# A change to a kernel

A Trainium2 kernel in Tile for eight cores. Each change is traced through the code before it is run; then its result is given, and at the end why.

## The inputs

From the reference program:

~~~python
kernel_name = 'mk_xattn_ffn_d1_seqx_r8_006601'
~~~

The reference program's inputs, by name, type and shape, before any split over the cores:

~~~text
x: bfloat16 [16, 128, 256]
ctx_1024: bfloat16 [16, 128, 128]
fside_BxSx2_0: bfloat16 [16, 128, 2]
L0_xattn_Wq: bfloat16 [256, 256]
L0_xattn_Wkv: bfloat16 [128, 512]
L0_xattn_Wout: bfloat16 [256, 256]
L0_xattn_bout: bfloat16 [256]
L0_ffn_gate_w: bfloat16 [32, 256]
L0_ffn_w_gate_up: bfloat16 [32, 256, 352]
L0_ffn_w_down: bfloat16 [32, 176, 256]
L0_ffn_ws_gate_up: bfloat16 [256, 704]
L0_ffn_ws_down: bfloat16 [352, 256]
~~~

## The kernel

This version passes the check below. Parts that the changes do not touch are left out, as marked.

~~~python
import numpy as np
import concourse.bass as bass
from concourse import mybir
F32 = mybir.dt.float32
BF = mybir.dt.bfloat16
I32 = mybir.dt.int32
AL = mybir.AluOpType
AF = mybir.ActivationFunctionType
AX = mybir.AxisListType
EN = mybir.EngineType
GROUPS = [list(range(8))]
P = 128
EPS = 1e-5
MAGIC = 12582912.0
SCALE = float(1 / np.sqrt(8.0))
BOUND = float(75.0 * np.sqrt(8.0))
def input_shard_spec():
    return {}
FLAG_AT = 0.5
def _bf16_bits(a):
    import ml_dtypes
    return np.asarray(a, dtype=np.float32).astype(ml_dtypes.bfloat16)
def _constants():
# ... lines 24 to 35 left out
    frq = np.tile([1.0, 0.01], (P, 1))
# ... lines 37 to 44 left out
def kernel(tc, ins, outs):
# ... lines 46 to 57 left out
    V, S, G, T = nc.vector, nc.scalar, nc.gpsimd, nc.tensor
# ... lines 59 to 64 left out
    ):
        def mm(shape=(P, 512), dt=F32):
            return pmm.tile(list(shape), dt, tag="mm", name="mmt")
        def st(shape=(P, 512), dt=F32):
            return pst.tile(list(shape), dt, tag="st", name="stt")
        def sb(shape, dt, name):
            return cp.tile(list(shape), dt, name=name)
        def slow_path():
# ... lines 73 to 105 left out
            def norm_rows(src, dst):
                V.bn_stats(s6[:], src)
                V.bn_aggr(mv[:], s6[:])
                V.tensor_scalar(ve[:], mv[:, 1:2], EPS, None, AL.add)
                G.tensor_tensor(rs[:], ve[:], epsn[:], AL.pow)
                V.tensor_scalar(dst, src, mv[:, 0:1], rs[:], AL.subtract, AL.mult)
            def transpose2(dst, src):
                p = mm((P, 2, P))
                for c in range(2):
                    T.transpose(p[:, c, :], src[:, c * P:(c + 1) * P], idf[:])
                V.tensor_copy(dst, p[:])
            with tc.For_i(0, 16, 1) as i:
# ... lines 118 to 152 left out
                po = pfin.tile([P, 512], F32, tag="fin", name="z_o")
# ... lines 154 to 251 left out
        with tc.manual_schedule(engines={EN.PE, EN.Activation, EN.DVE, EN.Pool, EN.SP}):
# ... lines 253 to 256 left out
            def own(dst, src, b):
                nc.sync.dma_start(out=dst[:, b, :], in_=src[:, b, bass.ds(pid, 1), :].rearrange("s e d -> s (e d)"))
# ... lines 259 to 275 left out
            br = sb((1, 256), BF, "br")
# ... lines 277 to 279 left out
            NL = cl.shape[1]
# ... lines 281 to 298 left out
            warm = sb((P, 512), BF, "warm")
# ... lines 300 to 306 left out
            vaug = sb((P, 2, 32, 9), BF, "vaug")
# ... lines 308 to 310 left out
            dm = sb((1, 1), F32, "dm")
            S.activation(dm[:], warm[0:1, 0:1], AF.Sin)
            ft = [pfin.tile([P, 512], F32, tag="fin", name="warmps"), True]
            def fill(n, w=128, to=None):
                t, flag = (to, True) if to is not None else ft
                for _ in range(n):
                    T.matmul(t[:, 512 - w:512], lhsT=warm[:, 0:128], rhs=warm[:, 0:w], start=flag, stop=flag)
            fill(8, 512)
            wqsw, wksw = sb((P, 2, 256), BF, "wqsw"), sb((P, 256), BF, "wksw")
            def pairswap(ap):
                return ap.rearrange("p (a two) -> p a two", two=2)[:, :, ::-1]
            def pairs(ap):
                return ap.rearrange("p (a two) -> p a two", two=2)
            m4f = sb((P, 4, P), BF, "m4f")
            G.tensor_copy(m4f[:], m4.unsqueeze(2).broadcast_to([P, 4, P]))
            G.tensor_copy(pairs(wqsw[:].rearrange("p c d -> p (c d)")), pairswap(wqt[:].rearrange("p c d -> p (c d)")))
            G.tensor_copy(pairs(wksw[:]), pairswap(wkvt[:, 0:256]))
            idf = sb((P, P), F32, "idf")
            G.tensor_copy(idf[:], idb)
            arg = sb((P, 2, 2, 2, 2), F32, "arg")
            argf = arg[:].rearrange("p c b a f -> p (c b a f)")
# ... lines 332 to 335 left out
            xT, ctT, mv1, rs1, ctab = [None] * 2, [None] * 2, [None] * 2, [None] * 2, [None] * 2
            pks, pqs, x2ps, x2s, rs2 = [None] * 2, [None] * 2, [None] * 2, [None] * 2, [None] * 2
            x2n = [sb((P, 256), BF, f"x2n{b}") for b in range(2)]
            wt_ = [sb((P, 32, P), BF, f"wt{b}") for b in range(2)]
            def stats1(src, name):
                s6 = sb((P, 6), F32, name + "s")
                V.bn_stats(s6[:], src)
                mv = sb((P, 2), F32, name + "m")
                V.bn_aggr(mv[:], s6[:])
                ve = sb((P, 1), F32, name + "v")
                V.tensor_scalar(ve[:], mv[:, 1:2], EPS, None, AL.add)
                rs = sb((P, 1), F32, name + "r")
                G.tensor_tensor(rs[:], ve[:], epsn[:], AL.pow)
                return mv, rs
            def transposed(src, n, name, pool):
                pt = pool((P, n, P), BF)
                for c in range(n):
                    T.transpose(pt[:, c, :], src[:, c * P:(c + 1) * P], idb)
                r = sb((P, n, P), BF, name)
                S.activation(r[:], pt[:], AF.Copy)
                return r
            def rowsT(w, n, name, pool):
                p1 = pool((n, P), BF)
                T.transpose(p1[:], w[:], idb)
                t1 = sb((n, P), BF, name)
                S.activation(t1[:], p1[:], AF.Copy)
                return t1
            def kproj(b, pk):
                for h in range(2):
                    for c, w in enumerate((wkvt, wksw)):
                        T.matmul(pk[:, (h * 2 + c) * P:(h * 2 + c + 1) * P], lhsT=w[:, h * P:(h + 1) * P], rhs=ctT[b][:, 0, :], start=True, stop=True)
                pks[b] = pk
            def vproj(b, pool):
                pv = pool((P, 256))
                T.matmul(pv[:], lhsT=ctT[b][:, 0, :], rhs=wkvt[:, 256:512], start=True, stop=True)
                S.activation(vaug[:, b, :, 0:8], pv[:].rearrange("p (h d) -> p h d", d=8), AF.Copy)
            def qproj_x(b, pool):
                pq = pool()
                for h in range(2):
                    for s, w in enumerate((wqt, wqsw)):
                        for c in range(2):
                            T.matmul(pq[:, (h * 2 + s) * P:(h * 2 + s + 1) * P], lhsT=w[:, c, h * P:(h + 1) * P], rhs=xT[b][:, c, :], start=(h + s + c) == 0, stop=False)
                pqs[b] = pq
            def qproj_m(b, t1):
                for h in range(2):
                    for s in range(2):
                        T.matmul(pqs[b][:, (h * 2 + s) * P:(h * 2 + s + 1) * P], lhsT=nch[32:34, s * 256 + h * P:s * 256 + (h + 1) * P], rhs=t1[32:34, :], start=False, stop=h + s == 2)
            def table(t1, b, pool, name):
                p2 = pool((P, 2, P))
                for c in range(2):
                    T.matmul(p2[:, c, :], lhsT=cxt[:, b, c, :], rhs=t1[0:32, :], start=True, stop=True)
                r = sb((P, 2, P), F32, name)
                S.activation(r[:], p2[:], AF.Copy)
                return r
            def qsplit(b):
                w = sb((P, 34), BF, f"qw{b}")
                V.tensor_copy(w[:, 32:33], mv1[b][:, 0:1])
                V.tensor_tensor(w[:, 33:34], mv1[b][:, 0:1], w[:, 32:33], AL.subtract)
                V.tensor_scalar(w[:, 0:16], cs[:], rs1[b][:], None, AL.mult)
                V.scalar_tensor_tensor(w[:, 16:32], cs[:], rs1[b][:], w[:, 0:16], AL.mult, AL.subtract)
                return w
            def rope_mul(ps, tab, h):
                tt = wp.tile([P, 2, P], F32, tag="ropet", name="ropet")
                V.tensor_tensor(tt[:], ps[:, h * 256:(h + 1) * 256].rearrange("p (c t) -> p c t", c=2), tab[:], AL.mult)
                return tt
            def rope_add(tt, h, dst, E=V):
                E.tensor_tensor(dst[:, h, :], tt[:, 0], tt[:, 1], AL.add)
            def low_part(E, tt, hi, lo, f32, h):
                E.tensor_tensor(f32[:, h, :], tt[:, 0], tt[:, 1], AL.add)
                E.tensor_tensor(lo[:, h, :], f32[:, h, :], hi[:, h, :], AL.subtract)
            def mask_heads(E, dst, src, h):
                E.tensor_tensor(dst[:, h], src[:, h, :].unsqueeze(1).broadcast_to([P, 4, P]), m4f[:], AL.mult)
            kx, qx = sb((P, 4), F32, "kx"), sb((P, 4), F32, "qx")
            def absmax(dst, b, src):
                V.tensor_reduce(dst[:, b * 2:b * 2 + 2], src[:], AX.X, AL.max, apply_absolute_value=True)
            def terms(b):
                return [(km[b], qs[b])] + ([(km[b], qls[b]), (kml[b], qs[b])] if b == 0 else [])
            def score(b, h, tile, i, n, j):
                kk, qq = terms(b)[n]
                T.matmul(tile[:, j * P:(j + 1) * P], lhsT=kk[32 * i:32 * i + 32, h, j, :], rhs=qq[32 * i:32 * i + 32, h, :], start=n == 0 and j == 0, stop=n == len(terms(b)) - 1 and j == 3, tile_position=(32 * i, 0))
            def scores_par(b, h):
                sts = [st() for _ in range(4)]
                for n in range(len(terms(b))):
                    for j in range(4):
                        for i in range(4):
                            score(b, h, sts[i], i, n, j)
                return sts
            def scores_pair(b, h, i0):
                sts = [st() for _ in range(2)]
                for n in range(len(terms(b))):
                    for j in range(4):
                        for i in range(2):
                            score(b, h, sts[i], i0 + i, n, j)
                return sts
            def exp1(b, h, i, tile):
                hh = h * 16 + i * 4
                S.activation(wt_[b][:, hh:hh + 4, :].rearrange("p h t -> p (h t)"), tile[:], AF.Exp, scale=SCALE)
            ops_, ats, recs, atTs = [None] * 2, [None] * 2, [None] * 2, [None] * 2
            def pv_mm(b, h, rng):
                for i in rng:
                    for j in range(4):
                        hd = h * 16 + i * 4 + j
                        T.matmul(ops_[b][:, hd, :], lhsT=wt_[b][:, hd, :], rhs=vaug[:, b, hd, :], start=True, stop=True)
            def norm(b, h):
                hs = slice(h * 16, h * 16 + 16)
                V.reciprocal(recs[b][:, hs], ops_[b][:, hs, 8])
                V.tensor_tensor(ats[b][:, hs, :], ops_[b][:, hs, 0:8], recs[b][:, hs].unsqueeze(2).broadcast_to([P, 16, 8]), AL.mult)
            def att_alloc(b):
                dt = F32 if b == 0 else BF
                ops_[b] = mm((P, 32, 9))
                ats[b], recs[b], atTs[b] = sb((P, 32, 8), dt, f"at{b}"), sb((P, 32), F32, f"rec{b}"), sb((P, 2, P), BF, f"atT{b}")
            def at_T(b, h, pool=None):
                pt = (pool or mm)((P, P), F32 if b == 0 else BF)
                T.transpose(pt[:], ats[b][:, h * 16:h * 16 + 16, :].rearrange("p h d -> p (h d)"), idf[:] if b == 0 else idb)
                return pt
            def x2_base(b, pa, first):
                T.matmul(pa, lhsT=idb, rhs=xt[:, b, :], start=first, stop=False)
                T.matmul(pa, lhsT=onesb[0:1, :], rhs=br[:], start=False, stop=False)
                x2ps[b] = pa
            def x2_att(b, h):
                T.matmul(x2ps[b], lhsT=atTs[b][:, h, :], rhs=woutt[:, h, :], start=False, stop=h == 1)
            sac = [sb((88, 4, P), BF, f"sac{b}") for b in range(2)]
            def shared_up(xTn, half, tile):
                for n, off in enumerate((0, 352)):
                    for f in range(2):
                        for c in range(2):
                            o = off + (half * 2 + f) * 88
                            T.matmul(tile[0:88, (n * 2 + f) * P:(n * 2 + f + 1) * P], lhsT=wsgut[:, c, o:o + 88], rhs=xTn[:, c, :], start=c == 0, stop=c == 1)
            def shared_tanh(b, half, tile):
                th = sb((88, 256), F32, f"sth{b}{half}")
                S.activation(th[:], tile[0:88, 0:256], AF.Tanh, scale=0.5)
                return th
            def shared_act(b, half, tile, th):
                V.scalar_tensor_tensor(th[:], th[:], 1.0, tile[0:88, 0:256], AL.add, AL.mult)
                V.scalar_tensor_tensor(sac[b][:, half * 2:half * 2 + 2, :].rearrange("p f t -> p (f t)"), th[:], 0.5, tile[0:88, 256:512], AL.mult, AL.mult)
            def shared_down(b, fin, first):
                for f in range(4):
                    T.matmul(fin, lhsT=sac[b][:, f, :], rhs=wsdnt[:, f, :], start=(f == 0 and first), stop=f == 3)
            V.tensor_tensor(arg[:, 1], pos[:].unsqueeze(3).broadcast_to([P, 2, 2, 2]), frq.unsqueeze(1).unsqueeze(1).broadcast_to([P, 2, 2, 2]), AL.mult)
            V.tensor_scalar(arg[:, 0], arg[:, 1], float(np.pi / 2), None, AL.add)
            V.tensor_scalar(rn[:], argf, float(1 / (2 * np.pi)), MAGIC, AL.mult, AL.add)
            V.tensor_scalar(rn[:], rn[:], MAGIC, float(2 * np.pi), AL.subtract, AL.mult)
            V.tensor_tensor(rn[:], argf, rn[:], AL.subtract)
            V.tensor_scalar(rn[:], rn[:], 3.1415925, -3.1415925, AL.min, AL.max)
            pc = st((34, 256))
            for c in range(2):
                T.matmul(pc[:], lhsT=onesb[:, 0:34], rhs=wqt[:, c, :], start=c == 0, stop=c == 1)
            S.activation(nch[32:34, 0:256], pc[32:34], AF.Copy, scale=-1.0)
            xT[0] = transposed(xt[:, 0, :], 2, "xT0", st)
            S.activation(cs[:], rn[:], AF.Sin)
            mv1[0], rs1[0] = stats1(xt[:, 0, :], "ln10")
            ktw = sb((P, 32), BF, "ktw")
            V.tensor_copy(ktw[:, 0:16], cs[:])
            V.tensor_tensor(ktw[:, 16:32], cs[:], ktw[:, 0:16], AL.subtract)
            ctT[0] = transposed(ct[:, 0, :], 1, "ctT0", st)
            pk0 = mm()
            qproj_x(0, mm)
            kt = rowsT(ktw, 32, "ktT", st)
            kproj(0, pk0)
            gtT, gtm = sb((P, 2, 32), BF, "gtT"), sb((P, 2, 32), BF, "gtm")
            pgt = st((P, 2, 32), BF)
            ktab0 = table(kt, 0, st, "ktab0")
            for c in range(2):
                T.transpose(pgt[:, c, :], gt[:, c * P:(c + 1) * P], idb[0:32, 0:32])
            S.activation(pairs(nch[32:34, 256:512]), pairswap(pc[32:34]), AF.Copy, scale=-1.0)
            qw0 = qsplit(0)
            fill(2, 256)
            kh0, k32, kl0 = sb((P, 2, P), BF, "kh0"), sb((P, 2, P), F32, "k32"), sb((P, 2, P), BF, "kl0")
            km[0], kml[0] = sb((P, 2, 4, P), BF, "km0"), sb((P, 2, 4, P), BF, "kml0")
            kmx[0] = kh0
            qt0 = rowsT(qw0, 34, "qtT0", st)
            S.activation(gtT[:], pgt[:], AF.Copy)
            S.activation(gtm[:], pgt[:], AF.Copy, scale=-1.0 / 256)
            qproj_m(0, qt0)
            tk0 = rope_mul(pks[0], ktab0, 0)
            tk1 = rope_mul(pks[0], ktab0, 1)
            rope_add(tk0, 0, kh0)
            low_part(G, tk0, kh0, kl0, k32, 0)
            mask_heads(G, kml[0], kl0, 0)
            qtab0 = table(qt0, 0, mm, "qtab0")
            ctT[1] = transposed(ct[:, 1, :], 1, "ctT1", st)
            ktab1 = table(kt, 1, st, "ktab1")
            xT[1] = transposed(xt[:, 1, :], 2, "xT1", st)
            S.activation(dm[:], warm[0:1, 0:1], AF.Exp)
            qh0, q32, ql0 = sb((P, 2, P), BF, "qh0"), sb((P, 2, P), F32, "q32"), sb((P, 2, P), BF, "ql0")
            qs[0], qls[0] = qh0, ql0
            mask_heads(V, km[0], kh0, 0)
            tq0 = rope_mul(pqs[0], qtab0, 0)
            rope_add(tk1, 1, kh0)
            rope_add(tq0, 0, qh0)
            low_part(V, tq0, qh0, ql0, q32, 0)
            vproj(0, mm)
            fill(2, 256)
            low_part(G, tk1, kh0, kl0, k32, 1)
            mask_heads(G, kml[0], kl0, 1)
            s0 = scores_par(0, 0)
            tq1 = rope_mul(pqs[0], qtab0, 1)
            mask_heads(V, km[0], kh0, 1)
            rope_add(tq1, 1, qh0)
            low_part(V, tq1, qh0, ql0, q32, 1)
            for i in range(4):
                exp1(0, 0, i, s0[i])
            pgc = mm((P, 2, 32))
            kproj(1, mm())
            for c in range(2):
                T.matmul(pgc[:, c, :], lhsT=idb, rhs=gtT[:, c, :], start=c == 0, stop=False)
                for d in range(2):
                    T.matmul(pgc[:, c, :], lhsT=onesb, rhs=gtm[:, d, :], start=False, stop=c + d == 2)
            pw = mm((P, 2, 2, P), BF)
            for a in range(2):
                for c in range(2):
                    T.transpose(pw[:, c, a, :], woutt[:, a, c * P:(c + 1) * P], idb)
            fill(1, 256)
            s1 = scores_pair(0, 1, 0)
            exp1(0, 1, 0, s1[0])
            exp1(0, 1, 1, s1[1])
            gcT, gch, gcl = sb((P, 2, 32), F32, "gcT"), sb((P, 2, 32), BF, "gch"), sb((P, 2, 32), BF, "gcl")
            V.tensor_copy(gcT[:], pgc[:])
            V.tensor_copy(gch[:], pgc[:])
            G.tensor_tensor(gcl[:], gcT[:], gch[:], AL.subtract)
            woT = sb((P, 2, 2, P), BF, "woT")
            V.tensor_copy(woT[:], pw[:])
            mv1[1], rs1[1] = stats1(xt[:, 1, :], "ln11")
            kh1, qh1 = sb((P, 2, P), BF, "kh1"), sb((P, 2, P), BF, "qh1")
            km[1] = sb((P, 2, 4, P), BF, "km1")
            kmx[1], qs[1] = kh1, qh1
            tk0 = rope_mul(pks[1], ktab1, 0)
            tk1 = rope_mul(pks[1], ktab1, 1)
            s1 += scores_pair(0, 1, 2)
            exp1(0, 1, 2, s1[2])
            exp1(0, 1, 3, s1[3])
            qw1 = qsplit(1)
            rope_add(tk0, 0, kh1, G)
            rope_add(tk1, 1, kh1, G)
            for h in range(2):
                mask_heads(G, km[1], kh1, h)
            G.tensor_copy(wi[:, :, :, 0:2], ix2.unsqueeze(2).broadcast_to([P, 8, 4, 2]))
            att_alloc(0)
            pv_mm(0, 0, range(4))
            norm(0, 0)
            wg2, bTb, bT = sb((P, 2, 32), F32, "wg2"), sb((P, 2, P), BF, "bTb"), sb((P, 2), BF, "bT")
            pw2 = st((P, 2, 32))
            for a in range(2):
                for i, g in enumerate((gch, gcl)):
                    for c in range(2):
                        T.matmul(pw2[:, a, :], lhsT=woT[:, c, a, :], rhs=g[:, c, :], start=(i + c + a) == 0, stop=(i + c + a) == 3)
            pbt = st((P, 2, 2), BF)
            for c in range(2):
                T.transpose(pbt[:, c, 0:1], br[:, c * P:(c + 1) * P], idb[0:1, 0:1])
            V.tensor_copy(wg2[:], pw2[:])
            V.tensor_copy(bT[:], pbt[:, :, 0])
            V.tensor_copy(bTb[:], bT[:].unsqueeze(2).broadcast_to([P, 2, P]))
            pv_mm(0, 1, range(1))
            fill(2, 256)
            pv_mm(0, 1, range(1, 2))
            fill(1, 256)
            fb = pfin.tile([P, 512], F32, tag="fin", name="lgx2")
            lg, pa0 = fb[:, 0:32], fb[:, 128:384]
            ft[0], ft[1] = fb, False
            sel = sb((P, 32), F32, "sel")
            V.tensor_copy(sel[:], zt)
            x2all = sb((P, 2, 8, P), BF, "x2all")
            iotm = sb((P, P, 8), BF, "iotm")
            mall, wall = sb((P, 8, 4), BF, "mall"), sb((P, 8, 4), BF, "wall")
            oall = [sb((P, 8, 256), BF, f"oall{b}") for b in range(2)]
            with tc.collective(replica_groups=GROUPS, shared_outs=[x2all[:], mall[:], wall[:], tka[:], yall[:], oall[0][:], oall[1][:]], sems=10) as cc:
                sx0, sx1, sm, sw, stk, sy0, sy1, so1, so0a, so0b = cc.sems
                atF = sb((P, 2, P), F32, "atF")
                pv_mm(0, 1, range(2, 4))
                norm(0, 1)
                pts = [at_T(0, 0, st)]
                for i, g in enumerate((gch, gcl)):
                    for j, w in enumerate((xT[0], bTb)):
                        for c in range(2):
                            T.matmul(lg, lhsT=w[:, c, :], rhs=g[:, c, :], start=(i + j + c) == 0, stop=False)
                x2_base(0, pa0, False)
                fill(1, 128)
                pts.append(at_T(0, 1, st))
                for h in range(2):
                    V.tensor_copy(atF[:, h, :], pts[h][:])
                    S.activation(atTs[0][:, h, :], pts[h][:], AF.Copy)
                T.matmul(lg, lhsT=atF[:, 0, :], rhs=wg2[:, 0, :], start=False, stop=False)
                x2_att(0, 0)
                qt1 = rowsT(qw1, 34, "qtT1", mm)
                fill(4, 128)
                pts.append(at_T(0, 1, st))
                V.tensor_copy(atF[:, 1, :], pts[1][:])
                S.activation(atTs[0][:, 1, :], pts[1][:], AF.Copy)
                fill(4, 128)
                T.matmul(lg, lhsT=atF[:, 1, :], rhs=wg2[:, 1, :], start=False, stop=False)
                x2_att(0, 1)
                qproj_x(1, mm)
                qproj_m(1, qt1)
                qtab1 = table(qt1, 1, mm, "qtab1")
                vproj(1, mm)
                ft[0], ft[1] = st(), True
                gmx, g8, t8 = sb((P, 8), F32, "gmx"), sb((P, 8), F32, "g8"), sb((P, 8), F32, "t8")
                k8, mk = sb((P, 8), I32, "k8"), sb((P, 32), BF, "mk")
                lgv = lg.rearrange("p (g e) -> p g e", e=4)
                V.tensor_reduce(gmx[:], lgv, AX.X, AL.max)
                s6 = sb((P, 6), F32, "ln20s")
                V.bn_stats(s6[:], pa0)
                V.max(g8[:], gmx[:])
                mv2, ve2, rs2[0] = sb((P, 2), F32, "ln20m"), sb((P, 1), F32, "ln20v"), sb((P, 1), F32, "ln20r")
                V.bn_aggr(mv2[:], s6[:])
                V.tensor_scalar(k8[:], gmx[:], g8[:, 2:3], None, AL.is_ge)
                V.tensor_scalar(ve2[:], mv2[:, 1:2], EPS, None, AL.add)
                V.copy_predicated(sel[:].rearrange("p (g e) -> p g e", e=4), k8[:].unsqueeze(2).broadcast_to([P, 8, 4]), lgv)
                G.tensor_tensor(rs2[0][:], ve2[:], epsn[:], AL.pow)
                tq0 = rope_mul(pqs[1], qtab1, 0)
                V.max(t8[:], sel[:])
                rope_add(tq0, 0, qh1)
                V.tensor_scalar(mk[:], sel[:], t8[:, 5:6], None, AL.is_ge)
                cc.remote_dma_broadcast_einops(mall[:], mk[:], remote_sem=sm, rearrange="R p (S f) -> S p R f")
                x2s[0] = sb((P, 256), F32, "x2_0")
                S.activation(x2s[0][:], pa0, AF.Copy)
                for c in range(2):
                    V.tensor_scalar(x2n[0][:, c * P:(c + 1) * P], pa0[:, c * P:(c + 1) * P], mv2[:, 0:1], rs2[0][:], AL.subtract, AL.mult)
                    cc.remote_dma_broadcast_einops(x2all[:, c], x2n[0][:, c * P:(c + 1) * P], remote_sem=(sx0, sx1)[c], repeat="R p f -> S p R f")
                nb, es, er = sb((P, 1), F32, "nb"), sb((P, 1), F32, "es"), sb((P, 1), F32, "er")
                ew, wg = sb((P, 32), F32, "ew"), sb((P, 32), BF, "wg")
                V.tensor_scalar(nb[:], t8[:, 0:1], rs2[0][:], -1.0, AL.mult, AL.mult)
                fill(9, 128)
                s2 = scores_par(1, 0)
                exp1(1, 0, 0, s2[0])
                cc.wait_inc(sm, 16, acquire=[mall[:]])
                tq1 = rope_mul(pqs[1], qtab1, 1)
                rope_add(tq1, 1, qh1)
                S.activation(ew[:], sel[:], AF.Exp, bias=nb[:], scale=rs2[0][:], accum_out=es[:])
                pp_ = mm()
                pp = pp_[:, 0:32].rearrange("p (b e) -> p b e", e=4)
                fill(3, 128, pp_)
                T.matmul(pp, lhsT=ust, rhs=mall[:], start=True, stop=False)
                T.matmul(pp, lhsT=nI, rhs=mall[:], start=False, stop=False)
                for b in range(7):
                    T.matmul(pp[:, b + 1:8, :], lhsT=onesb, rhs=mall[:, b, :].unsqueeze(1).broadcast_to([P, 7 - b, 4]), start=False, stop=b == 6)
                x2nT0 = transposed(x2n[0], 2, "x2nT0", mm)
                up0 = [pfin.tile([P, 512], F32, tag="fin", name="up0"), None]
                shared_up(x2nT0, 0, up0[0])
                psm = sb((P, 8, 4), BF, "psm")
                absmax(kx, 0, kh0)
                absmax(kx, 1, kh1)
                absmax(qx, 0, qh0)
                V.tensor_scalar(psm[:], pp, 1000.0, None, AL.add)
                D = sb((P, 8, 48, 4), BF, "D")
                for b in range(0, 8, 2):
                    V.tensor_tensor(D[:, b:b + 2], io48.unsqueeze(1).broadcast_to([P, 2, 48, 4]), psm[:, b:b + 2].unsqueeze(2).broadcast_to([P, 2, 48, 4]), AL.is_equal)
                    if b == 0:
                        V.reciprocal(er[:], es[:])
                        V.tensor_scalar(wg[:], ew[:], er[:], 8.0, AL.mult, AL.mult)
                        cc.remote_dma_broadcast_einops(wall[:], wg[:], remote_sem=sw, rearrange="R p (S f) -> S p R f")
                cc.wait_inc(sx0, 16, acquire=[x2all[:, 0]])
                cc.wait_inc(sx1, 16, acquire=[x2all[:, 1]])
                cc.wait_inc(sw, 16, acquire=[wall[:]])
                G.tensor_copy(iotm[:], iot.unsqueeze(2).broadcast_to([P, P, 8]))
                G.tensor_copy(wi[:, :, :, 2], wall[:])
                for i in range(1, 4):
# ... lines 693 to 698 left out
                def gather(c):
                    for b in range(8):
                        T.matmul(pgx[c][:, 0:192], lhsT=x2all[:, c, b, :], rhs=D[:, b].rearrange("p s e -> p (s e)"), start=b == 0, stop=b == 7)
                fill(4, 256, pgx[0])
                absmax(qx, 1, qh1)
                gather(0)
                gather(1)
                V.tensor_copy(xg[:, 0, :], pgx[0][:, 0:192])
                V.tensor_copy(xg[:, 1, :], pgx[1][:, 0:192])
                th0 = [None] * 2
                th0[0] = shared_tanh(0, 0, up0[0])
                shared_act(0, 0, up0[0], th0[0])
                s3 += scores_pair(1, 1, 2)
                exp1(1, 1, 2, s3[2])
# ... lines 713 to 718 left out
                xs = xg[:].rearrange("p c (s e) -> p c s e", e=4)
                ptk = mm()
                fill(3, 256, ptk)
                pes, sgs, pys = [], [], []
                for pr in range(2):
                    pe = st((88, 2, 4, 48))
                    for sd in range(2):
                        e = pr * 2 + sd
                        for f in range(4):
                            for c in range(2):
                                T.matmul(pe[:, sd, f, :], lhsT=wgut[:, e, c, f * 88:(f + 1) * 88], rhs=xs[:, c, :, e], start=c == 0, stop=c == 1)
                    pes.append(pe)
                    sg = sb((88, 2, 2, 48), F32, f"esg{pr}")
                    S.activation(sg[:], pe[:, :, 0:2, :], AF.Tanh, scale=0.5)
                    sgs.append(sg)
                for pr in range(2):
                    for sd in range(2):
                        for b in range(8):
                            T.matmul(ptk[64 * sd:64 * sd + 48, pr * 3:pr * 3 + 3], lhsT=D[:, b, :, pr * 2 + sd], rhs=wi[:, b, pr * 2 + sd, :], start=b == 0, stop=b == 7, tile_position=(0, 64 * sd))
                T.matmul(ptk[0:16, 8:12], lhsT=hind, rhs=kq[:], start=True, stop=True)
                def expert_act(pr):
                    V.scalar_tensor_tensor(sgs[pr][:], sgs[pr][:], 1.0, pes[pr][:, :, 0:2, :], AL.add, AL.mult)
                    V.tensor_tensor(ac[:, pr], sgs[pr][:], pes[pr][:, :, 2:4, :], AL.mult)
                def expert_down(pr):
                    py = st()
                    for sd in range(2):
                        for kc in range(2):
                            T.matmul(py[64 * sd:64 * sd + 48, 0:256], lhsT=ac[:, pr, sd, kc, :], rhs=wdnt[:, pr * 2 + sd, kc, :], start=kc == 0, stop=kc == 1, tile_position=(0, 64 * sd))
                    pys.append(py)
                def expert_out(pr):
                    V.tensor_scalar(yt[0:48, pr, :], pys[pr][0:48, 0:256], wsl[0:48, pr:pr + 1], None, AL.mult)
                    S.activation(yt[64:112, pr, :], pys[pr][64:112, 0:256], AF.Copy, scale=wsl[64:112, pr:pr + 1])
                    for o0 in (0, 64):
                        cc.remote_dma_broadcast_einops(yall[o0:o0 + 48, pr], yt[o0:o0 + 48, pr], remote_sem=(sy0, sy1)[pr], repeat="R p f -> S p R f")
                att_alloc(1)
                pv_mm(1, 0, range(4))
                up0[1] = mm()
                expert_act(0)
                expert_down(0)
                pv_mm(1, 1, range(4))
                ptk3 = ptk[:, 0:6].rearrange("p (q k) -> p q k", k=3)
                V.tensor_reduce(kqm[:], ptk[0:16, 8:12], AX.X, AL.max)
                for o0 in (0, 64):
                    V.tensor_copy(wsl[o0:o0 + 48, :], ptk3[o0:o0 + 48, :, 2])
                V.tensor_scalar(tks[0:16, 2:3], kqm[:], BOUND, None, AL.is_le)
                expert_act(1)
                expert_down(1)
                shared_up(x2nT0, 1, up0[1])
                for o0 in (0, 64):
                    V.tensor_reduce(tks[o0:o0 + 48, 0:2], ptk3[o0:o0 + 48, :, 0:2], AX.X, AL.add)
                for o0 in (0, 64):
                    cc.remote_dma_broadcast_einops(tka[o0:o0 + 48], tks[o0:o0 + 48], remote_sem=stk, repeat="R p f -> S p R f")
                expert_out(0)
                expert_out(1)
                for h in range(2):
                    norm(1, h)
                    pt = at_T(1, h)
                    S.activation(atTs[1][:, h, :], pt[:], AF.Copy)
                th0[1] = shared_tanh(0, 1, up0[1])
                cc.wait_inc(stk, 32, acquire=[tka[:]])
                rel = sb((P, 2, 8), BF, "rel")
                DT = sb((P, 2, P, 8), BF, "DT")
                def dt(pr):
                    for g in range(2):
                        V.tensor_tensor(DT[:, pr, g * 64:g * 64 + 64, :], iotm[:, g * 64:g * 64 + 64, :], rel[:, pr, :].unsqueeze(1).broadcast_to([P, 64, 8]), AL.is_equal)
                V.tensor_scalar(rel[:], tka[:, :, 0:2].rearrange("p r a -> p a r"), rcol[:], None, AL.subtract)
                dt(0)
                dt(1)
                shared_act(0, 1, up0[1], th0[1])
                pa1 = mm((P, 256))
                x2_base(1, pa1[:], True)
                x2_att(1, 0)
                x2_att(1, 1)
                mv3, rs2[1] = stats1(pa1[:], "ln21")
                V.tensor_scalar(x2n[1][:], pa1[:], mv3[:, 0:1], rs2[1][:], AL.subtract, AL.mult)
                x2s[1] = sb((P, 256), F32, "x2_1")
                S.activation(x2s[1][:], pa1[:], AF.Copy)
                fin0 = pfin.tile([P, 512], F32, tag="fin", name="fin0")
                cc.wait_inc(sy0, 32, acquire=[yall[:, 0]])
                cc.wait_inc(sy1, 32, acquire=[yall[:, 1]])
                for pr in range(2):
                    for r in range(8):
                        T.matmul(fin0[:, 0:256], lhsT=DT[:, pr, :, r], rhs=yall[:, pr, r, :], start=(pr + r == 0), stop=False)
                shared_down(0, fin0[:, 0:256], False)
                of0 = sb((P, 256), BF, "of0")
                V.tensor_tensor(of0[:], fin0[:, 0:256], x2s[0][:], AL.add)
                for p0, sem in ((0, so0a), (64, so0b)):
                    cc.remote_dma_broadcast_einops(oall[0][p0:p0 + 64], of0[p0:p0 + 64], remote_sem=sem, repeat="R p f -> S p R f")
                x2nT1 = transposed(x2n[1], 2, "x2nT1", mm)
                up1 = [st(), st()]
                shared_up(x2nT1, 0, up1[0])
                shared_up(x2nT1, 1, up1[1])
                th1 = [shared_tanh(1, half, up1[half]) for half in range(2)]
                for half in range(2):
                    shared_act(1, half, up1[half], th1[half])
                fin1 = mm((P, 256))
                shared_down(1, fin1[:], True)
                fl = sb((P, 8, 3), BF, "fl")
                V.tensor_scalar(fl[:, :, 0:2], tka[:, :, 0:2], 0.0, flm[:, 0:1], AL.is_equal, AL.mult)
                V.tensor_scalar(fl[:, :, 2], tka[:, :, 2], 1.0, flm[:, 1:2], AL.is_lt, AL.mult)
                pfl = mm((1, 24))
                T.matmul(pfl[:], lhsT=onesb[:, 0:1], rhs=fl[:], start=True, stop=True)
                flf, fli = sb((1, 1), F32, "flf"), sb((1, 1), I32, "fli")
                V.tensor_reduce(flf[:], pfl[:], AX.X, AL.max)
                V.tensor_scalar(fli[:], flf[:], FLAG_AT, None, AL.is_ge)
                of1 = sb((P, 256), BF, "of1")
                V.tensor_tensor(of1[:], fin1[:], x2s[1][:], AL.add)
                cc.remote_dma_broadcast_einops(oall[1][:], of1[:], remote_sem=so1, repeat="R p f -> S p R f")
                cc.wait_inc(so0a, 16, acquire=[oall[0][0:64]])
                cc.wait_inc(so0b, 16, acquire=[oall[0][64:128]])
                cc.wait_inc(so1, 16, acquire=[oall[1][:]])
            ov = out.rearrange("(two e) s d -> s two e d", two=2)
            for p0 in (0, 64):
                nc.sync.dma_start(out=ov[p0:p0 + 64, 0], in_=oall[0][p0:p0 + 64])
            nc.sync.dma_start(out=ov[:, 1], in_=oall[1][:])
        flag = nc.values_load(fli[0:1, 0:1], min_val=0, max_val=1)
        with tc.If(flag > 0):
            slow_path()
~~~

## The check

Each version is built for the chip and then run in the instruction-level simulator with its race detector on. The run must end, and the outputs must be finite and agree with the reference within bounds. A version can fail by a data race, a semaphore race, a deadlock, NaN or inf, wrong values, a read of memory that it has not written, or a refusal by the build. The simulator fills memory that was never written with NaN and refuses most reads of bytes that still belong to an earlier tile. Tile gives a tile its slot at its first write; tiles of one tag take their slots in the order in which the code first writes them, while other ready work may be reordered; a deadlock over slots is found when the kernel is built. The race detector takes semaphore waits and drains, with what follows from them, as order. Queue order serves between TensorE's matmuls and transposes, except in the row-tile case below; on another engine it does not order a compute instruction's write after an earlier compute instruction's read, whatever the distance. It also counts as data races, when nothing orders them, two engines on one PSUM bank and 32-partition quadrant, reads included; two matmuls from different row tiles of one tiling mode into one bank and quadrant; and two Pool instructions in which different Q7 cores both read or both write the same 16 partitions, the cores being counted from each operand's start partition. A wait on an engine's compute instruction covers its earlier compute instructions. Most reads of SBUF or PSUM bytes last written under another tensor's name are refused, padding included.

## Change 1, to the kernel above

~~~diff
--- before.py
+++ after.py
@@ -435,14 +435,14 @@
                 for i in rng:
                     for j in range(4):
                         hd = h * 16 + i * 4 + j
-                        T.matmul(ops_[b][:, hd, :], lhsT=wt_[b][:, hd, :], rhs=vaug[:, b, hd, :], start=True, stop=True)
+                        T.matmul(ops_[b][h][:, hd % 16, :], lhsT=wt_[b][:, hd, :], rhs=vaug[:, b, hd, :], start=True, stop=True)
             def norm(b, h):
                 hs = slice(h * 16, h * 16 + 16)
-                V.reciprocal(recs[b][:, hs], ops_[b][:, hs, 8])
-                V.tensor_tensor(ats[b][:, hs, :], ops_[b][:, hs, 0:8], recs[b][:, hs].unsqueeze(2).broadcast_to([P, 16, 8]), AL.mult)
-            def att_alloc(b):
+                V.reciprocal(recs[b][:, hs], ops_[b][h][:, :, 8])
+                V.tensor_tensor(ats[b][:, hs, :], ops_[b][h][:, :, 0:8], recs[b][:, hs].unsqueeze(2).broadcast_to([P, 16, 8]), AL.mult)
+            def att_alloc(b, p1):
                 dt = F32 if b == 0 else BF
-                ops_[b] = mm((P, 32, 9))
+                ops_[b] = [mm((P, 16, 9)), p1((P, 16, 9))]
                 ats[b], recs[b], atTs[b] = sb((P, 32, 8), dt, f"at{b}"), sb((P, 32), F32, f"rec{b}"), sb((P, 2, P), BF, f"atT{b}")
             def at_T(b, h, pool=None):
                 pt = (pool or mm)((P, P), F32 if b == 0 else BF)
@@ -468,6 +468,12 @@
             def shared_act(b, half, tile, th):
                 V.scalar_tensor_tensor(th[:], th[:], 1.0, tile[0:88, 0:256], AL.add, AL.mult)
                 V.scalar_tensor_tensor(sac[b][:, half * 2:half * 2 + 2, :].rearrange("p f t -> p (f t)"), th[:], 0.5, tile[0:88, 256:512], AL.mult, AL.mult)
+            def shared_silu(b, half, tile):
+                sg = sb((88, 256), F32, f"ssg{b}{half}")
+                S.activation(sg[:], tile[0:88, 0:256], AF.Silu)
+                return sg
+            def shared_mul(b, half, tile, sg):
+                V.tensor_tensor(sac[b][:, half * 2:half * 2 + 2, :].rearrange("p f t -> p (f t)"), sg[:], tile[0:88, 256:512], AL.mult)
             def shared_down(b, fin, first):
                 for f in range(4):
                     T.matmul(fin, lhsT=sac[b][:, f, :], rhs=wsdnt[:, f, :], start=(f == 0 and first), stop=f == 3)
@@ -545,8 +551,12 @@
             for a in range(2):
                 for c in range(2):
                     T.transpose(pw[:, c, a, :], woutt[:, a, c * P:(c + 1) * P], idb)
+            pbt = mm((P, 2, 2), BF)
+            for c in range(2):
+                T.transpose(pbt[:, c, 0:1], br[:, c * P:(c + 1) * P], idb[0:1, 0:1])
             fill(1, 256)
             s1 = scores_pair(0, 1, 0)
+            fill(2, 256)
             exp1(0, 1, 0, s1[0])
             exp1(0, 1, 1, s1[1])
             gcT, gch, gcl = sb((P, 2, 32), F32, "gcT"), sb((P, 2, 32), BF, "gch"), sb((P, 2, 32), BF, "gcl")
@@ -555,6 +565,9 @@
             G.tensor_tensor(gcl[:], gcT[:], gch[:], AL.subtract)
             woT = sb((P, 2, 2, P), BF, "woT")
             V.tensor_copy(woT[:], pw[:])
+            bTb, bT = sb((P, 2, P), BF, "bTb"), sb((P, 2), BF, "bT")
+            V.tensor_copy(bT[:], pbt[:, :, 0])
+            V.tensor_copy(bTb[:], bT[:].unsqueeze(2).broadcast_to([P, 2, P]))
             mv1[1], rs1[1] = stats1(xt[:, 1, :], "ln11")
             kh1, qh1 = sb((P, 2, P), BF, "kh1"), sb((P, 2, P), BF, "qh1")
             km[1] = sb((P, 2, 4, P), BF, "km1")
@@ -570,21 +583,16 @@
             for h in range(2):
                 mask_heads(G, km[1], kh1, h)
             G.tensor_copy(wi[:, :, :, 0:2], ix2.unsqueeze(2).broadcast_to([P, 8, 4, 2]))
-            att_alloc(0)
+            att_alloc(0, st)
             pv_mm(0, 0, range(4))
             norm(0, 0)
-            wg2, bTb, bT = sb((P, 2, 32), F32, "wg2"), sb((P, 2, P), BF, "bTb"), sb((P, 2), BF, "bT")
+            wg2 = sb((P, 2, 32), F32, "wg2")
             pw2 = st((P, 2, 32))
             for a in range(2):
                 for i, g in enumerate((gch, gcl)):
                     for c in range(2):
                         T.matmul(pw2[:, a, :], lhsT=woT[:, c, a, :], rhs=g[:, c, :], start=(i + c + a) == 0, stop=(i + c + a) == 3)
-            pbt = st((P, 2, 2), BF)
-            for c in range(2):
-                T.transpose(pbt[:, c, 0:1], br[:, c * P:(c + 1) * P], idb[0:1, 0:1])
             V.tensor_copy(wg2[:], pw2[:])
-            V.tensor_copy(bT[:], pbt[:, :, 0])
-            V.tensor_copy(bTb[:], bT[:].unsqueeze(2).broadcast_to([P, 2, P]))
             pv_mm(0, 1, range(1))
             fill(2, 256)
             pv_mm(0, 1, range(1, 2))
@@ -609,7 +617,7 @@
                         for c in range(2):
                             T.matmul(lg, lhsT=w[:, c, :], rhs=g[:, c, :], start=(i + j + c) == 0, stop=False)
                 x2_base(0, pa0, False)
-                fill(1, 128)
+                fill(6, 128)
                 pts.append(at_T(0, 1, st))
                 for h in range(2):
                     V.tensor_copy(atF[:, h, :], pts[h][:])
@@ -627,7 +635,6 @@
                 qproj_x(1, mm)
                 qproj_m(1, qt1)
                 qtab1 = table(qt1, 1, mm, "qtab1")
-                vproj(1, mm)
                 ft[0], ft[1] = st(), True
                 gmx, g8, t8 = sb((P, 8), F32, "gmx"), sb((P, 8), F32, "g8"), sb((P, 8), F32, "t8")
                 k8, mk = sb((P, 8), I32, "k8"), sb((P, 32), BF, "mk")
@@ -642,11 +649,11 @@
                 V.tensor_scalar(ve2[:], mv2[:, 1:2], EPS, None, AL.add)
                 V.copy_predicated(sel[:].rearrange("p (g e) -> p g e", e=4), k8[:].unsqueeze(2).broadcast_to([P, 8, 4]), lgv)
                 G.tensor_tensor(rs2[0][:], ve2[:], epsn[:], AL.pow)
-                tq0 = rope_mul(pqs[1], qtab1, 0)
                 V.max(t8[:], sel[:])
-                rope_add(tq0, 0, qh1)
                 V.tensor_scalar(mk[:], sel[:], t8[:, 5:6], None, AL.is_ge)
                 cc.remote_dma_broadcast_einops(mall[:], mk[:], remote_sem=sm, rearrange="R p (S f) -> S p R f")
+                tq0 = rope_mul(pqs[1], qtab1, 0)
+                rope_add(tq0, 0, qh1)
                 x2s[0] = sb((P, 256), F32, "x2_0")
                 S.activation(x2s[0][:], pa0, AF.Copy)
                 for c in range(2):
@@ -655,7 +662,7 @@
                 nb, es, er = sb((P, 1), F32, "nb"), sb((P, 1), F32, "es"), sb((P, 1), F32, "er")
                 ew, wg = sb((P, 32), F32, "ew"), sb((P, 32), BF, "wg")
                 V.tensor_scalar(nb[:], t8[:, 0:1], rs2[0][:], -1.0, AL.mult, AL.mult)
-                fill(9, 128)
+                fill(16, 128)
                 s2 = scores_par(1, 0)
                 exp1(1, 0, 0, s2[0])
                 cc.wait_inc(sm, 16, acquire=[mall[:]])
@@ -669,6 +676,7 @@
                 T.matmul(pp, lhsT=nI, rhs=mall[:], start=False, stop=False)
                 for b in range(7):
                     T.matmul(pp[:, b + 1:8, :], lhsT=onesb, rhs=mall[:, b, :].unsqueeze(1).broadcast_to([P, 7 - b, 4]), start=False, stop=b == 6)
+                vproj(1, mm)
                 x2nT0 = transposed(x2n[0], 2, "x2nT0", mm)
                 up0 = [pfin.tile([P, 512], F32, tag="fin", name="up0"), None]
                 shared_up(x2nT0, 0, up0[0])
@@ -735,6 +743,7 @@
                     for sd in range(2):
                         for b in range(8):
                             T.matmul(ptk[64 * sd:64 * sd + 48, pr * 3:pr * 3 + 3], lhsT=D[:, b, :, pr * 2 + sd], rhs=wi[:, b, pr * 2 + sd, :], start=b == 0, stop=b == 7, tile_position=(0, 64 * sd))
+                S.activation(dm[:], warm[0:1, 0:1], AF.Silu)
                 T.matmul(ptk[0:16, 8:12], lhsT=hind, rhs=kq[:], start=True, stop=True)
                 def expert_act(pr):
                     V.scalar_tensor_tensor(sgs[pr][:], sgs[pr][:], 1.0, pes[pr][:, :, 0:2, :], AL.add, AL.mult)
@@ -750,7 +759,7 @@
                     S.activation(yt[64:112, pr, :], pys[pr][64:112, 0:256], AF.Copy, scale=wsl[64:112, pr:pr + 1])
                     for o0 in (0, 64):
                         cc.remote_dma_broadcast_einops(yall[o0:o0 + 48, pr], yt[o0:o0 + 48, pr], remote_sem=(sy0, sy1)[pr], repeat="R p f -> S p R f")
-                att_alloc(1)
+                att_alloc(1, mm)
                 pv_mm(1, 0, range(4))
                 up0[1] = mm()
                 expert_act(0)
@@ -764,6 +773,7 @@
                 expert_act(1)
                 expert_down(1)
                 shared_up(x2nT0, 1, up0[1])
+                fill(4, 256, ptk)
                 for o0 in (0, 64):
                     V.tensor_reduce(tks[o0:o0 + 48, 0:2], ptk3[o0:o0 + 48, :, 0:2], AX.X, AL.add)
                 for o0 in (0, 64):
@@ -774,17 +784,17 @@
                     norm(1, h)
                     pt = at_T(1, h)
                     S.activation(atTs[1][:, h, :], pt[:], AF.Copy)
-                th0[1] = shared_tanh(0, 1, up0[1])
+                th0[1] = shared_silu(0, 1, up0[1])
                 cc.wait_inc(stk, 32, acquire=[tka[:]])
                 rel = sb((P, 2, 8), BF, "rel")
                 DT = sb((P, 2, P, 8), BF, "DT")
-                def dt(pr):
+                def dt(pr, E):
                     for g in range(2):
-                        V.tensor_tensor(DT[:, pr, g * 64:g * 64 + 64, :], iotm[:, g * 64:g * 64 + 64, :], rel[:, pr, :].unsqueeze(1).broadcast_to([P, 64, 8]), AL.is_equal)
+                        E.tensor_tensor(DT[:, pr, g * 64:g * 64 + 64, :], iotm[:, g * 64:g * 64 + 64, :], rel[:, pr, :].unsqueeze(1).broadcast_to([P, 64, 8]), AL.is_equal)
                 V.tensor_scalar(rel[:], tka[:, :, 0:2].rearrange("p r a -> p a r"), rcol[:], None, AL.subtract)
-                dt(0)
-                dt(1)
-                shared_act(0, 1, up0[1], th0[1])
+                dt(0, V)
+                dt(1, V)
+                shared_mul(0, 1, up0[1], th0[1])
                 pa1 = mm((P, 256))
                 x2_base(1, pa1[:], True)
                 x2_att(1, 0)
@@ -808,9 +818,9 @@
                 up1 = [st(), st()]
                 shared_up(x2nT1, 0, up1[0])
                 shared_up(x2nT1, 1, up1[1])
-                th1 = [shared_tanh(1, half, up1[half]) for half in range(2)]
+                th1 = [shared_silu(1, half, up1[half]) for half in range(2)]
                 for half in range(2):
-                    shared_act(1, half, up1[half], th1[half])
+                    shared_mul(1, half, up1[half], th1[half])
                 fin1 = mm((P, 256))
                 shared_down(1, fin1[:], True)
                 fl = sb((P, 8, 3), BF, "fl")
@@ -831,6 +841,6 @@
             for p0 in (0, 64):
                 nc.sync.dma_start(out=ov[p0:p0 + 64, 0], in_=oall[0][p0:p0 + 64])
             nc.sync.dma_start(out=ov[:, 1], in_=oall[1][:])
-        flag = nc.values_load(fli[0:1, 0:1], min_val=0, max_val=1)
+            flag = nc.values_load(fli[0:1, 0:1], min_val=0, max_val=1)
         with tc.If(flag > 0):
             slow_path()
~~~

### Trace

1. The hunks in order.
- `pv_mm`, `norm`, `att_alloc`: the single (P,32,9) accumulator becomes two (P,16,9) tiles, one tag `mm`, one from `p1`.
- `shared_silu`/`shared_mul` added beside the tanh form, writing `sac`.
- `pbt` moves from `st` to `mm`, with `fill(2, 256)` added after the first score pair.
- `bT`, `bTb` move earlier.
- `att_alloc(0, st)`; `wg2` is left alone on its line.
- `fill(1,128)` becomes 6, and `fill(9,128)` becomes 16.
- `vproj(1, mm)` moves after the `pp` matmuls.
- `tq0` and its add move after the `mall` send.
- A Silu warm-up writes `dm`.
- `att_alloc(1, mm)`; `fill(4, 256, ptk)` after `shared_up(x2nT0, 1, up0[1])`.
- Silu for shared half 1 and batch 1; `dt` takes an engine, V both times.
- `values_load` moves inside the manual schedule.

2. Index check of the split. For h=0, i=0, j=0, hd=0 goes to `[0][:, 0]`. For h=0, i=3, j=3, hd=15 goes to `[0][:, 15]`. For h=1, i=0, hd=16 goes to `[1][:, 0]`. For h=1, i=3, j=3, hd=31 goes to `[1][:, 15]`. `norm` reads all 16 heads, column 8 and columns 0:8, and writes `recs`/`ats` at `hs`, 16 wide. Shapes agree: (P,16,8) against a (P,16,8) broadcast.

3. Silu arithmetic. The old form gives (tanh(g/2)+1)·g·0.5·u, which is g·sigmoid(g)·u. `shared_mul` gives silu(g)·u, the same. `sg[:]` is (88,256) F32 in SBUF, and `tile[0:88, 256:512]` is one PSUM input, legal for VectorE. `half=0` of batch 0 keeps `shared_tanh` with `shared_act`, so no mixed pair arises.

4. Does `pbt` in `mm` block? First writes run `pk1` (from `kproj(1, mm())`), `pgc`, `pw`, `pbt`. If three slots exist, `pbt` needs one back. `pgc` is last read by `V.tensor_copy(gch[:], pgc[:])`, which needs only `pgc` and comes before the `woT` and `bT` copies on V. V work before it is the batch 0 rope, fed by earlier matmuls. The slot returns. `br` and `idb` are the operands it had before, and `bT` is written before `bTb` reads it, both before the `lg` matmuls.

5. `att_alloc(0, st)`. `ops_[0][1]` is first written in `pv_mm(0, 1, range(1))`, after `pw2`. The four `s1` score tiles are released by `exp1(0,1,0..3)`, all earlier. `pw2` goes after `V.tensor_copy(wg2[:], pw2[:])`. `norm(0, 1)` releases the new tile before the `pts` copies on V. Three `pts` tiles fit beside it.

6. Moved `vproj(1, mm)`. It reads `ctT[1]` and `wkvt`, both long written, and writes `vaug[:, 1, :, 0:8]`, first read by `pv_mm(1, 0, ...)` much later. `pqs[1]` is released by `tq1`, before the `psm` read on V, and `pv` is released by its ScalarE copy. The slots turn over. `tq0` still precedes `s2`, whose matmuls read `qh1[:, 0]`.

7. How many `mm` slots can there be? The pool lines are left out, but PSUM has 8 banks, and each pool tile is padded to a bank. `scores_par` writes `sts[0]` to `sts[3]` in the innermost loop at n=0, j=0, before any of the four is finished, so `st` holds at least 4. `pfin` holds at least 1. Thus `mm` has at most 8 − 4 − 1 = 3.

8. The batch 1 section, run by hand with 3 `mm` slots. First writes under the tag:
- `fill(3, 256, ptk)`: `ptk` takes slot a.
- `pv_mm(1, 0, range(4))`: `ops_[1][0]` takes slot b.
- `pv_mm(1, 1, range(4))`: `ops_[1][1]` takes slot c. Before the change this wrote the tile already in b.
- `shared_up(x2nT0, 1, up0[1])`: `up0[1] = mm()` was only symbolic earlier, so its slot is needed here, a fourth.

9. Who can give a slot back to `up0[1]`? Question: does `ptk` go free first? Its last accesses are now `fill(4, 256, ptk)` and then `V.tensor_reduce(tks[...], ptk3[...])`. The fill is TensorE work written after `shared_up(...)`. The block is under `tc.manual_schedule(engines={EN.PE, EN.Activation, EN.DVE, EN.Pool, EN.SP})`, which fixes each listed engine to the written order. The fill therefore sits behind the blocked `shared_up` and slot a stays held.

10. Does `ops_[1][0]` go free instead? Its last read is in `norm(1, 0)` on V. In V's order before it stand the `kqm` reduce, the `wsl` copies, `expert_act(1)`, the two `tks` reduces, and V's half of both `expert_out` calls. `expert_down(1)` precedes `shared_up`, so the `expert_out` inputs arrive. The `tks` reduces read `ptk` columns 0:6, while the fill writes columns 256:512 of the same bank, earlier in the code. The Trainium skill's PSUM page says a TensorE write and a VectorE read in one bank and quadrant collide whatever the columns, and dependency tracking serializes such a pair within a tensor. The reduces therefore wait for the fill.

11. The ring closes: `shared_up` waits for a slot; slots b and c wait for `norm(1, 0)` and `norm(1, 1)`; these wait in V's order for the `tks` reduces; the reduces wait for `fill(4, 256, ptk)`; the fill waits on TensorE for `shared_up`. Slot a waits for the same fill. With 2 `mm` slots it is worse: `ops_[1][1]` already finds `ptk` and `ops_[1][0]` holding both.

12. Was the ring open before? There, `ptk`, `ops_[1]` and `up0[1]` made exactly three, so `shared_up` had its slot and the reduces followed no fill. Both the second `mm` accumulator and the added fill are needed for the ring.

13. Remaining places. `fill` with `start=True` on `ptk` clears bits and not data, so columns 0:12 would keep their values. The longer fills on `fb` touch columns 384:512 with flag False, apart from `lg` at 0:32 and `pa0` at 128:384. `dt(·, V)` is unchanged work. `fli` is written before the moved `values_load`. No semaphore count changes.

14. Weighing: the data paths and Silu form hold, but the slot ring in steps 8 to 11 does not depend on timing. The one soft point is whether VectorE order is truly kept under `manual_schedule`; if `norm(1, 0)` could pass the reduces, the ring would open. The forecast is a slot deadlock found at build.

Verdict before the run: it deadlocks (chance of passing: 10 in 100).

### Result

The version deadlocked.

~~~text
concourse.bass_interp.DeadlockException: Deadlock detected!
Tile mmt_915 (needed by I-950, InstMatmult from kernel.py::463) is waiting for a slot of tag 'mm' of pool 'pmm' (bufs=3); all of that tag's slots are held by mmt_818, mmt_894, mmt_895.
If the tiles on a line above must be live at the same time, raise bufs= for their tag or give some of them another tag.
Core 0, ins I-951, InstMatmult from kernel.py::463 deadlocked waiting for instruction I-950, InstMatmult from kernel.py::463 to start in instruction I-951
Core 0, ins I-952, InstMatmult from kernel.py::463 deadlocked waiting for instruction I-951, InstMatmult from kernel.py::463 to start in instruction I-952
Core 0, ins I-956, InstMatmult from kernel.py::463 deadlocked waiting for instruction I-951, InstMatmult from kernels/tile_own_2
~~~

## Trying a fix

Steps 8 to 11 found it: mmt_915 is `up0[1]`, I-950 its first `shared_up` matmul, mmt_818 `ptk`, mmt_894 and mmt_895 the `ops_[1]` halves; bufs=3. The last line is cut. A repair must take one tile off `mm`; `st` has room for `ops_[1][1]`.

~~~diff
--- before.py
+++ after.py
@@ -760,5 +760,5 @@
                     for o0 in (0, 64):
                         cc.remote_dma_broadcast_einops(yall[o0:o0 + 48, pr], yt[o0:o0 + 48, pr], remote_sem=(sy0, sy1)[pr], repeat="R p f -> S p R f")
-                att_alloc(1, mm)
+                att_alloc(1, st)
                 pv_mm(1, 0, range(4))
                 up0[1] = mm()
~~~

`mm` then carries only `ptk`, `ops_[1][0]` and `up0[1]`, so `shared_up` starts and `fill(4, 256, ptk)` and the reduces follow. In `st`, likely four slots, `pe` 0, `pe` 1, `py` 0 and `ops_[1][1]` fit; `py` 1 takes the slot that `expert_act(0)` freed, and `norm(1, 1)` precedes `up1`. Unrun until now are the Silu lines and the moved `values_load`, which may hide a second fault; passing is still the likelier end. Chance of passing: 83 in 100.

The patched version passed the check.

The pass confirms that taking `ops_[1][1]` from `st` cures the slot ring and that no second fault follows in the check; the patched version was not run on a chip. The batch 1 split and every fill are kept. That `st` has room rests on a left-out pool line and on step 7's bound. The sentence "A repair must take one tile off `mm`" is too strict: by step 12 the ring also needs the added fill, so placing `fill(4, 256, ptk)` before `shared_up(x2nT0, 1, up0[1])` would open it as well. `up0[1] = mm()` is another place to mend. The Silu hunks and the moved `values_load` were not tested alone.

## Why change 1 failed

A tile gets its slot at its first write, and a slot returns only after the last access of its holder. A last access queued behind the waiting matmul, or waiting for work that is queued behind it, therefore never comes. Before the change a single `ops_[1]` tile left `up0[1]` its slot, and no fill on `ptk` stood between `shared_up` and the `tks` reduces.

On a chip. The build stops while the instructions are being ordered, so no program exists and nothing reaches a chip.

The trace in hindsight. Steps 8 to 11 decided it. Step 7 bounded the hidden pool size at "at most 8 − 4 − 1 = 3"; the message confirms 3, so the 2-slot case in step 11 falls away. With 3 for `mm` and at least 1 for `pfin`, the same count leaves `st` exactly four, which the patched version uses.

Step 12 is false in "the reduces followed no fill": `fill(3, 256, ptk)` already preceded them. It came before the blocked `shared_up`, so the conclusion stands. Step 13 is false in "The longer fills on `fb`": of the two, `fill(6, 128)` is on `fb`, while `fill(16, 128)` comes after `ft[0], ft[1] = st(), True` and writes that `st` tile.

Step 9 read `manual_schedule` as fixing the written order, which no printed line defines. The deadlock supports that reading and settles step 14's doubt for this build.

To carry over. When a change adds a tile to a tag, as by splitting one PSUM accumulator in two, or adds a later access to a tile, count the tag's holders at each first write. Where no slot is left, check that at least one holder's final access, an added filler matmul included, does not wait, in its own queue or through another engine, for the matmul that needs the slot.
